# A change to a kernel

A Trainium2 kernel in raw Bass. Each change is traced through the code before it is run; then its result is given, and at the end why.

## The inputs

From the reference program:

~~~python
kernel_name = 'mk_perceiver_d1_seqx_r2_97bf9a'
~~~

The reference program's inputs, by name, type and shape:

~~~text
x: float32 [4, 128, 512]
ctx_1024: float32 [4, 2048, 512]
fside_BxS2_0: float32 [4, 2048]
mask_BxS2_bk0: bool [4, 2048]
L0_xattn_Wq_w: float32 [512, 512]
L0_xattn_Wq_b: float32 [512]
L0_xattn_Wkv_w: float32 [1024, 512]
L0_xattn_Wkv_b: float32 [1024]
L0_xattn_out_w: float32 [512, 512]
L0_xattn_out_b: float32 [512]
L0_attn_Wq: float32 [512, 512]
L0_attn_bq: float32 [512]
L0_attn_Wk: float32 [512, 512]
L0_attn_bk: float32 [512]
L0_attn_Wv: float32 [512, 512]
L0_attn_bv: float32 [512]
L0_attn_Wo: float32 [512, 512]
L0_attn_bo: float32 [512]
L0_ffn_gate_w: float32 [512, 8]
L0_ffn_w1: float32 [8, 512, 2048]
L0_ffn_w2: float32 [8, 2048, 512]
~~~

## The kernel

This version passes the check below. Parts that the changes do not touch are left out, as marked.

~~~python
import math
from contextlib import ExitStack
import concourse.bass as bass
from concourse import mybir
ALU = mybir.AluOpType
ACT = mybir.ActivationFunctionType
AX = mybir.AxisListType
F32 = mybir.dt.float32
F32R = mybir.dt.float32r
BF16 = mybir.dt.bfloat16
I32 = mybir.dt.int32
U8 = mybir.dt.uint8
P = 128
B, T, D = 4, 128, 512
SK = 2048
H, DH = 16, 32
KC = D // P
NCH = SK // P
NJ = B * NCH
STRIPS = P // DH
E, F = 8, 2048
CAP = 2 * T // E
FC = F // P
HALF = D // 2
NQ = F // D
SLOTS = 4
HV = DH + 1
MASKED = 1.0e30
FIRST = NCH - 1
EPS_LN = 1e-5
LO, HI = 1e-7, 1.0 - 1e-7
EXP_LO, EXP_HI = math.exp(LO), math.exp(HI)
SCALE = DH ** -0.5
def decoder_layer(nc, x, ctx_t, key_bias, key_mask, wq, wk, wv, bv, wo, bo, bias_cols,
                  sq, sk, sv, sbv, so, sbo, gate, w1, w2, out):
    with ExitStack() as ctx:
        def sb(name, shape, dt=F32):
            return ctx.enter_context(nc.sbuf_tensor(name, shape, dt))
        def sem(name):
            return ctx.enter_context(nc.semaphore(name))
        att_w = sb("att_w", [P, 8, KC, D])
        wq_s, wk_s, wv_s, wo_s, sq_s, sk_s, sv_s, so_s = (att_w[:, i] for i in range(8))
        ot_s = att_w[:, 6, 0].rearrange("p (k t) -> p k t", k=KC)
        w_hi = sb("w_hi", [P, SLOTS, KC, D], F32R)
        w_lo = sb("w_lo", [P, SLOTS, KC, D], F32R)
        ctx_hi, ctx_lo = w_hi[:, 0, :, 0:P], w_lo[:, 0, :, 0:P]
        x_s = sb("x_s", [P, B, D])
        norm = sb("norm", [P, B, D])
        gcol = sb("gcol", [P, E])
        qk = sb("qk", [P, 2, B, KC, T])
        qt, kt2 = qk[:, 0], qk[:, 1]
        tr_gate = qt
        state = sb("state", [P, B, D])
        total = sb("total", [P, B, H])
        neg_max = sb("neg_max", [P, B, H])
        sums = sb("sums", [P, H])
        cols = sb("cols", [P, 4, KC])
        gate_s = sb("gate_s", [P, KC, E])
        gate_sum = sb("gate_sum", [P, E])
        ones = sb("ones", [P, P])
        ident = sb("ident", [P, P])
        bias3 = sb("bias3", [P, P], BF16)
        ones3 = sb("ones3", [P, P], BF16)
        mc = sb("mc", [P, H])
        negm = sb("negm", [P, H])
        mdiff = sb("mdiff", [P, H])
        alpha = sb("alpha", [P, H])
        norm_c = sb("norm_c", [P, B, H])
        stats = sb("stats", [P, B, 6])
        stats_last = sb("stats_last", [P, 2, 6])
        aggr = sb("aggr", [P, B, 2])
        rstd = sb("rstd", [P, B])
        minus_half = sb("minus_half", [P, B])
        shift = sb("shift", [P, B])
        table = sb("table", [1, 2 * (NJ + 1) + 2], I32)
        gsm = sb("gsm", [P, 4, B * E])
        gred = sb("gred", [P, 4, B])
        top8 = sb("top8", [B * E, 8])
        slot_t = sb("slot_t", [P, B * E])
        iota_s = sb("iota_s", [P, CAP])
        attention = ExitStack()
        def early(name, shape, dt=F32):
            return attention.enter_context(nc.sbuf_tensor(name, shape, dt))
        tr_hi = early("tr_hi", [P, KC, B * T], F32R)
        tr_lo = early("tr_lo", [P, KC, B * T], F32R)
        big_a = early("big_a", [P, H, P])
        ctx_s = early("ctx_s", [P, KC, P])
        kt_s = early("kt_s", [P, KC, P])
        q_now = early("q_now", [P, KC, T])
        values = ExitStack()
        v_s = values.enter_context(nc.sbuf_tensor("v_s", [P, B, H, HV], F32))
        values.close()
        onehot_s = early("onehot_s", [P, B * E * CAP], F32R)
        weighted_s = early("weighted_s", [P, B * E * CAP])
        early("rest_of_v", [P, B * H * HV - 2 * B * E * CAP])
        bv_b = early("bv_b", [P, D])
        bo_b = early("bo_b", [P, D])
        start = ExitStack()
        def first(name, shape, dt=F32):
            return start.enter_context(nc.sbuf_tensor(name, shape, dt))
        mask_s = first("mask_s", [NJ, P], U8)
        kb_s = first("kb_s", [NJ, P])
        kb_m = first("kb_m", [NJ, P])
        kb_3 = first("kb_3", [NJ, 3, P], BF16)
        idx = first("idx", [NJ, 8])
        tri = first("tri", [NJ, NJ])
        slots = first("slots", [NJ, NJ + 1])
        pick = first("pick", [NJ, NJ + 1])
        start.close()
        big_b = early("big_b", [P, H, P])
        attention.close()
        ht_hi = sb("ht_hi", [P, FC, P], F32R)
        ht_lo = sb("ht_lo", [P, FC, P], F32R)
        xin_hi = sb("xin_hi", [P, KC, P], F32R)
        xin_lo = sb("xin_lo", [P, KC, P], F32R)
        x_now = sb("x_now", [P, KC, P])
        h_s = sb("h_s", [P, 2, D])
        y_s = sb("y_s", [P, D])
        y_hi = sb("y_hi", [P, D], F32R)
        y_lo = sb("y_lo", [P, D], F32R)
        back_now = sb("back_now", [P, T], F32R)
        rounded = sb("rounded", [P, B, D], BF16)
        prob_t = ctx_s[0:B * E, 0]
        work = ctx_s[0:B * E, 1:3]
        chosen = kt_s[0:B * E, 0:3]
        norm_hi, norm_lo = (t[:].rearrange("p k n -> p (k n)").rearrange("p (b n) -> p b n", b=B) for t in (tr_hi, tr_lo))
        onehot = onehot_s[:].rearrange("p (b e s) -> p b e s", b=B, e=E)
        weighted = weighted_s[:].rearrange("p (e b s) -> p e b s", b=B, e=E)
        spread = q_now
        of_group = ctx_s[:, 3].rearrange("p (g m) -> p g m", g=KC)
        row_sums = kt_s[:, 3]
        xin = qk[:].rearrange("p i b k t -> p (i b k t)").rearrange("p (k e n) -> p k e n", k=KC, e=E)
        spare = state[:].rearrange("p b d -> p (b d)")
        back = spare[:, 0:E * T].rearrange("p (e t) -> p e t", e=E)
        ps = ctx.enter_context(nc.psum_tensor("ps", [P, 4, 512], F32))
        pk = ctx.enter_context(nc.psum_tensor("pk", [P, 512], F32))
        pv = ctx.enter_context(nc.psum_tensor("pv", [P, 512], F32))
        po = ctx.enter_context(nc.psum_tensor("po", [P, 2, 512], F32))
        banks = [ps[:, 0], ps[:, 1], ps[:, 2], ps[:, 3], pk[:], pv[:], po[:, 0], po[:, 1]]
        gate_total = pv[:, 0:E]
        listed = ps[:, 2]
        def logits_of(b):
            return (po[:, 0] if b == B - 1 else ps[:, 0])[:, b * E:(b + 1) * E]
        rows3 = nc.dram_tensor("rows3", [NJ, 3, P], BF16, kind="Internal").ap()
        in_mask, in_wk, in_wv, in_bo, in_sb, in_gate, in_cols, in_bv = (sem(f"in_{n}") for n in (
            "mask", "wk", "wv", "bo", "sb", "gate", "cols", "bv"))
        in_wq, in_wo, in_sq, in_sk, in_sv, in_so = (sem(f"in_{n}") for n in ("wq", "wo", "sq", "sk", "sv", "so"))
        att_hi_ok = sem("att_hi_ok"); att_lo_ok = sem("att_lo_ok")
        wq_hi_ok = sem("wq_hi_ok"); wq_lo_ok = sem("wq_lo_ok")
        in_x = [sem(f"in_x{b}") for b in range(B)]
        rows_out = sem("rows_out")
        consts = sem("consts")
        act_ok = sem("act_ok"); place_mm = sem("place_mm")
        pick_ok = sem("pick_ok"); table_mm = sem("table_mm"); table_ok = sem("table_ok"); rows_ok = sem("rows_ok")
        ctx_in = sem("ctx_in"); bias_in = sem("bias_in"); ctx_hi_ok = sem("ctx_hi_ok"); ctx_lo_ok = sem("ctx_lo_ok"); k_mm = sem("k_mm"); v_mm = sem("v_mm")
        k_out = sem("k_out"); v_out = sem("v_out"); s_mm = sem("s_mm"); q_staged = sem("q_staged"); q_first = sem("q_first")
        negm_ok = sem("negm_ok"); mdiff_ok = sem("mdiff_ok"); alpha_ok = sem("alpha_ok"); p_ok = sem("p_ok"); pt_mm = sem("pt_mm")
        pt_dve = sem("pt_dve"); pt_act = sem("pt_act"); pv_mm = sem("pv_mm"); ot_out = sem("ot_out"); bt_mm = sem("bt_mm"); summed = sem("summed")
        loop_dve = sem("loop_dve"); total_ok = sem("total_ok")
        var_ok = sem("var_ok"); rstd_ok = sem("rstd_ok"); shift_ok = sem("shift_ok")
        dchain = sem("dchain"); pchain = sem("pchain")
        normed = [sem(f"normed{i}") for i in range(5)]
        normed_fourth = sem("normed_fourth")
        tr_mm = [sem(f"tr_mm{i}") for i in range(5)]
        tr_hi_ok = [sem(f"tr_hi_ok{i}") for i in range(5)]
        tr_lo_ok = [sem(f"tr_lo_ok{i}") for i in range(4)]
        q_mm = sem("q_mm"); q_out = sem("q_out")
        o_mm = sem("o_mm"); o_out = sem("o_out")
        q2_mm = sem("q2_mm"); k2_mm = sem("k2_mm"); v2_mm = sem("v2_mm")
        norm_hi_ok = sem("norm_hi_ok"); norm_lo_ok = sem("norm_lo_ok"); last_lo_ok = sem("last_lo_ok"); last_mm = sem("last_mm"); last_out = sem("last_out"); last_resid = sem("last_resid"); ones_ok = sem("ones_ok"); resid_ok = sem("resid_ok"); first_hi_ok = sem("first_hi_ok"); first_lo_ok = sem("first_lo_ok");  spread_ok = sem("spread_ok")
        q2_act = sem("q2_act"); q2_out = sem("q2_out"); k2_out = sem("k2_out"); v2_out = sem("v2_out")
        s2_mm = sem("s2_mm"); e2_ok = sem("e2_ok"); p2_ok = sem("p2_ok"); pv2_mm = sem("pv2_mm"); pv2_out = sem("pv2_out"); ot2_out = sem("ot2_out"); inv_ok = sem("inv_ok"); inv_mm = sem("inv_mm"); ot_ok = sem("ot_ok")
        o2_mm = sem("o2_mm"); o2_out = sem("o2_out")
        g_mm = sem("g_mm"); gate_mm = sem("gate_mm"); gate_sum_ok = sem("gate_sum_ok"); g_sub = sem("g_sub"); g_exp = sem("g_exp"); g_ok = sem("g_ok"); pt_g = sem("pt_g")
        slot_ok = sem("slot_ok"); slot_mm = sem("slot_mm"); onehot_ok = sem("onehot_ok"); weighted_ok = sem("weighted_ok")
        xin_mm = sem("xin_mm"); xin_dve = sem("xin_dve"); xin_act = sem("xin_act")
        back_mm = sem("back_mm"); back_ok = sem("back_ok")
        raw_in = [sem(f"raw_in{i}") for i in range(2 * NQ)]
        hi_ok = sem("hi_ok"); lo_ok = sem("lo_ok")
        tile_mm = sem("tile_mm")
        x_now_ok = sem("x_now_ok"); second_round = sem("second_round"); xin_staged = sem("xin_staged"); back_staged = sem("back_staged")
        gelu_ok = sem("gelu_ok"); ht_mm = sem("ht_mm"); ht_hi_ok = sem("ht_hi_ok"); ht_lo_ok = sem("ht_lo_ok")
        y_ok = sem("y_ok"); y_hi_ok = sem("y_hi_ok"); y_lo_ok = sem("y_lo_ok"); sc_mm = sem("sc_mm")
        rounded_ok = sem("rounded_ok"); summed_up = sem("summed_up"); res_ok = sem("res_ok"); res_pool = sem("res_pool"); stored = sem("stored")
        SPLITS = ((wv_s, 1, in_wv), (sv_s, 3, in_sv), (wo_s, 2, in_wo), (sq_s, 1, in_sq), (sk_s, 0, in_sk), (so_s, 1, in_so))
        TURN_BANKS = [[6, 7, 5, 3], [4, 4, 0, 7], [5, 4, 1, 2], [4] * 4, [1, 2, 3, 1]]
# ... lines 187 to 205 left out
        def of_batch(tensor, b):
            return tensor[:, :, b * T:(b + 1) * T]
# ... lines 208 to 230 left out
        def _(sp):
# ... lines 232 to 234 left out
            sp.dma_start(ctx_s[:], ctx_t[FIRST]).then_inc(ctx_in, 16)
# ... lines 236 to 239 left out
            def load_chunk(t):
                j = chunk_j(sp, t)
                sp.dma_start(ctx_s[:], ctx_t[bass.ds(j, 1)].rearrange("a p k n -> (a p) k n")).then_inc(ctx_in, 16)
# ... lines 243 to 294 left out
        def _(pool):
# ... lines 296 to 313 left out
            g.iota(iota_s[:], pattern=[[1, CAP]], base=1, channel_multiplier=0,
# ... lines 315 to 350 left out
            for i in range(KC):
                g.tensor_copy(spread[:, i].rearrange("p (j d) -> p j d", d=DH),
                              ident[:].rearrange("p (j d) -> p j d", d=DH)[:, :, i:i + 1].broadcast_to([P, STRIPS, DH])).then_inc(spread_ok, 1)
# ... lines 354 to 362 left out
            for half in range(2):
                now = slice(2 * half, 2 * half + 2)
                pool.wait_ge(onehot_ok, half + 1)
                g.tensor_tensor(weighted.rearrange("p e b s -> p b e s")[:, now], onehot[:, now],
                                by_batch(3)[:, now].unsqueeze(3).broadcast_to([P, 2, E, CAP]), ALU.mult).then_inc(weighted_ok, 1)
            def stage_input(e):
                pool.wait_ge(tile_mm, e * 8 - 4)
                now = xin[:, :, bass.ds(e, 1)].rearrange("p k a n -> p (k a) n")
                g.tensor_copy(x_now[:], now).then_inc(x_now_ok, 1)
                g.tensor_copy(xin_hi[:], now).then_inc(x_now_ok, 1)
# ... lines 373 to 388 left out
        def _(act):
# ... lines 390 to 438 left out
            def split_chunk(t):
                act.wait_ge(ctx_in, t * 16 + 16)
                act.wait_ge(v_mm, t + 1)
                a.copy(ctx_hi, ctx_s[:]).then_inc(ctx_hi_ok, 1)
# ... lines 443 to 584 left out
            def gelu(e, q):
# ... lines 586 to 588 left out
                a.activation(h_s[:, q % 2], (pk, pv)[q % 2][:], ACT.Gelu_apprx_tanh).then_inc(gelu_ok, 1)
# ... lines 590 to 634 left out
        def _(dve):
            v = nc.vector
            links = [0]
            def link(ins):
                ins.then_inc(dchain, 1)
                links[0] += 1
                dve.wait_ge(dchain, links[0])
            def statistics(b, negate=False):
                link(v.bn_stats(stats[:, b], x_s[:, b]))
                link(v.bn_aggr(aggr[:, b], stats[:, b]))
# ... lines 645 to 647 left out
            def negated_mean(b):
                link(v.tensor_scalar(aggr[:, b, 0:1], aggr[:, b, 0:1], -1.0, None, ALU.mult))
# ... lines 650 to 663 left out
            link(v.tensor_scalar(idx[:, 2:3], idx[:, 0:1], float(NCH), None, ALU.is_ge))
            for b in range(2, B):
                link(v.scalar_tensor_tensor(idx[:, 2:3], idx[:, 0:1], float(b * NCH), idx[:, 2:3], ALU.is_ge, ALU.add))
            link(v.scalar_tensor_tensor(idx[:, 1:2], idx[:, 2:3], -float(NCH), idx[:, 0:1], ALU.mult, ALU.add))
            link(v.tensor_scalar(idx[:, 6:7], idx[:, 1:2], float(NCH - 1), None, ALU.is_equal))
# ... lines 669 to 673 left out
            link(v.tensor_reduce(idx[:, 3:4], mask_s[:], AX.X, ALU.max))
# ... lines 675 to 680 left out
            link(v.tensor_copy(idx[:, 4:5], listed[0:NJ, 0:1]))
# ... lines 682 to 695 left out
            def v_evacuate(t):
                dve.wait_ge(v_mm, t + 2)
                v.tensor_tensor(v_s[:, 0].rearrange("p (j g) d -> p j g d", j=STRIPS)[:, :, :, 0:DH],
                                heads(pv[:]), heads(bv_b[:]), ALU.add).then_inc(v_out, 1)
            def split_chunk(t):
                dve.wait_ge(ctx_hi_ok, t + 1)
                v.tensor_tensor(ctx_lo, ctx_s[:], ctx_hi, ALU.subtract).then_inc(ctx_lo_ok, 1)
            def k_evacuate(t):
                dve.wait_ge(k_mm, t + 1)
                v.tensor_tensor(kt_s[:], pk[:].rearrange("p (g k) -> p g k", g=KC),
                                cols[:, 1].unsqueeze(2).broadcast_to([P, KC, P]), ALU.add).then_inc(k_out, 1)
# ... lines 707 to 714 left out
            link(ins)
            split_att(0)
            def queries(c):
                dve.wait_ge(q_mm, c + 1)
                v.tensor_scalar(q_now[:, c], ps[:, c, 0:T], cols[:, 0, c:c + 1], SCALE, ALU.add, ALU.mult).then_inc(q_first, 1)
# ... lines 720 to 737 left out
            def by_head(row):
                return row.rearrange("p (c g) -> p g c", c=STRIPS).unsqueeze(3).broadcast_to([P, KC, STRIPS, DH])
# ... lines 740 to 772 left out
            def reciprocals(first, end):
                now = slice(first, end)
                link(v.tensor_scalar(norm_c[:, now], neg_max[:, now], 0.1 * MASKED, None, ALU.is_lt))
                link(v.tensor_tensor(total[:, now], norm_c[:, now], total[:, now], ALU.mult))
                link(v.reciprocal(total[:, now], total[:, now]))
                link(v.tensor_tensor(norm_c[:, now], norm_c[:, now], total[:, now], ALU.mult))
# ... lines 779 to 860 left out
            def values_out(b):
                dst = v_s[:, b].rearrange("p (j g) d -> p j g d", j=STRIPS)[:, :, :, 0:DH]
                dve.wait_ge(v2_mm, b + 1)
                link(v.tensor_tensor(dst, heads(banks[V2_BANKS[b]]), heads(bv_b[:]), ALU.add))
# ... lines 865 to 871 left out
            for c in range(KC):
                dve.wait_ge(q2_act, c + 1)
                link(v.tensor_scalar(qt[:, :, c], qt[:, :, c], SCALE, LO, ALU.mult, ALU.max))
# ... lines 875 to 902 left out
            def self_bias(b):
                dve.wait_ge(o2_mm, b + 1)
                link(v.tensor_tensor(norm[:, b], banks[OUT_BANKS[b]], bo_b[:], ALU.add))
# ... lines 906 to 909 left out
            def last_output(half):
                now = slice(half * HALF, (half + 1) * HALF)
                dve.wait_ge(last_mm, half + 1)
                v.tensor_tensor(norm[:, B - 1, now], banks[LAST_OUT_BANKS[half]][:, now], bo_b[:, now], ALU.add).then_inc(last_out, 1)
                dve.wait_ge(last_out, 2 * half + 1)
                v.tensor_scalar(norm[:, B - 1, now], norm[:, B - 1, now], LO, HI, ALU.max, ALU.min).then_inc(last_out, 1)
                dve.wait_ge(last_out, 2 * half + 2)
                v.tensor_tensor(x_s[:, B - 1, now], x_s[:, B - 1, now], norm[:, B - 1, now], ALU.add).then_inc(last_resid, 1)
            def last_statistics():
# ... lines 919 to 922 left out
                link(ins)
                link(v.bn_aggr(aggr[:, b], stats_last[:].rearrange("p h s -> p (h s)")))
                negated_mean(b)
                v.tensor_scalar(rstd[:, b:b + 1], aggr[:, b, 1:2], EPS_LN, None, ALU.add).then_inc(var_ok, 1)
            def gate_statistics(b):
                dve.wait_ge(resid_ok, b + 1)
                statistics(b, True)
            clamp_probs(0, 0)
            clamp_probs(0, 1)
            dve.wait_ge(gate_mm, 1)
            v.tensor_copy(gate_sum[:], gate_total).then_inc(gate_sum_ok, 1)
            values_out(B - 1)
            split_first(1, 0)
            inverse_sums(0)
            clamp_probs(1, 0)
            clamp_probs(1, 1)
            normalise(0)
            clamp_probs(2, 0)
            attended_lo(0)
            inverse_sums(1)
            clamp_probs(2, 1)
            normalise(1)
            clamp_probs(3, 0)
            inverse_sums(2)
            attended_lo(1)
            clamp_probs(3, 1)
            self_bias(0)
            normalise(2)
            self_residual(0)
            inverse_sums(3)
            attended_lo(2)
            gate_statistics(0)
            self_bias(1)
            normalise(3)
            self_residual(1)
            attended_lo(3)
            gate_statistics(1)
            self_bias(2)
            self_residual(2)
            last_output(0)
            last_output(1)
            gate_statistics(2)
            last_statistics()
            def centred_logits(b):
                dve.wait_ge(g_mm, b + 1)
                return v.scalar_tensor_tensor(gsm[:, 0, b * E:(b + 1) * E], gate_sum[:], aggr[:, b, 0:1], logits_of(b), ALU.mult, ALU.add)
            dve.wait_ge(g_mm, B - 1)
            dve.wait_ge(gate_sum_ok, 1)
            for b in range(B - 1):
                centred_logits(b)
            link(centred_logits(B - 1))
            dve.wait_ge(rstd_ok, 3 * B)
            def wide(row):
                return row.unsqueeze(2).broadcast_to([P, B, E])
            link(v.tensor_tensor(by_batch(0), by_batch(0), wide(rstd[:]), ALU.mult))
            link(v.tensor_reduce(gred[:, 0], by_batch(0), AX.X, ALU.max))
            v.tensor_tensor(by_batch(1), by_batch(0), wide(gred[:, 0]), ALU.subtract).then_inc(g_sub, 1)
            link(v.memset(chosen[:, 2], 0.0))
            dve.wait_ge(g_exp, 1)
            link(v.tensor_reduce(gred[:, 1], by_batch(2), AX.X, ALU.add))
# ... lines 983 to 990 stand in the diff
                if r == 1:
                    ins.then_inc(second_round, 1)
                    dve.wait_ge(second_round, 1)
                else:
                    link(ins)
                src = work[:, r % 2]
            link(v.tensor_scalar(chosen[:, 0], src, 0.0, None, ALU.is_lt))
            link(v.tensor_tensor_scan(chosen[:, 1], chosen[:, 0], chosen[:, 2], 0.0, ALU.add, ALU.add))
            v.tensor_tensor(chosen[:, 2], chosen[:, 0], chosen[:, 1], ALU.mult).then_inc(slot_ok, 1)
# ... lines 1000 to 1009 stand in the diff
                v.tensor_tensor(first_part(xin_lo, c), gathered(c)[:, :, 0], first_part(xin_hi, c), ALU.subtract).then_inc(first_lo_ok, 1)
            def all_experts(c):
                v.tensor_copy(xin_part(c), gathered(c)).then_inc(xin_dve, 1)
            first_lo(0)
            first_lo(1)
            first_lo(2)
            all_experts(2)
            first_lo(3)
            first_lo(4)
            all_experts(3)
            for c in range(5, 8):
                first_lo(c)
            split_first(3, 1)
            for i in range(2):
                dve.wait_ge(back_mm, i + 1)
                v.tensor_reduce(gcol[:, 4 * i:4 * i + 4], ps[:, i].rearrange("p (e t) -> p e t", e=4), AX.X, ALU.add).then_inc(back_ok, 1)
                v.tensor_scalar(back[:, 4 * i:4 * i + 4].rearrange("p e t -> p (e t)"), ps[:, i], 0.0, None, ALU.is_gt).then_inc(back_ok, 1)
            split_first(2, 3)
            def split_lo(e, i):
                dve.wait_ge(hi_ok, e * 8 + (i + 1))
                v.tensor_tensor(w_lo[:, i % SLOTS], att_w[:, i], w_hi[:, i % SLOTS], ALU.subtract).then_inc(lo_ok, 1)
            def transposed_lo(e, q):
                dve.wait_ge(ht_hi_ok, e * 4 + (q + 1))
                part = slice(q * 4, q * 4 + 4)
                v.tensor_tensor(ht_lo[:, part].rearrange("p c n -> p (c n)"), po[:, 1],
                                ht_hi[:, part].rearrange("p c n -> p (c n)"), ALU.subtract).then_inc(ht_lo_ok, 1)
            def expert(e, more):
                for q in range(NQ):
                    split_lo(e, NQ + q)
                    transposed_lo(e, q)
                if not more:
                    return
                for i in range(SLOTS - 1):
                    split_lo(e + 1, i)
                dve.wait_ge(tile_mm, e * 8 + 8)
                if isinstance(e, int) and e == 0:
                    dve.wait_ge(back_ok, 4)
                else:
                    dve.wait_ge(y_lo_ok, e)
                v.tensor_tensor(y_s[:], po[:, 0], gcol[:, bass.ds(e, 1)].broadcast_to([P, D]), ALU.mult).then_inc(y_ok, 1)
                split_lo(e + 1, SLOTS - 1)
                dve.wait_ge(y_hi_ok, e + 1)
                v.tensor_tensor(y_lo[:], y_s[:], y_hi[:], ALU.subtract).then_inc(y_lo_ok, 1)
            def last_half(half):
                cols = slice(half * HALF, (half + 1) * HALF)
                dve.wait_ge(tile_mm, E * 8 - 3 + half)
                dve.wait_ge(y_lo_ok, E - 1)
                v.tensor_scalar(y_s[:, cols], (po[:, 0], pk)[half][:, 0:HALF], gcol[:, E - 1:E], None, ALU.mult).then_inc(y_ok, 1)
                if half:
                    return
                dve.wait_ge(y_hi_ok, E + half)
                v.tensor_tensor(y_lo[:, cols], y_s[:, cols], y_hi[:, cols], ALU.subtract).then_inc(y_lo_ok, 1)
            expert(0, True)
            with dve.Fori(1, E - 1) as e:
                expert(e, True)
            expert(E - 1, False)
            last_half(0)
            last_half(1)
            for b in range(B):
                dve.wait_ge(rounded_ok, B + b + 1)
                v.tensor_tensor(x_s[:, b, HALF:D], x_s[:, b, HALF:D], rounded[:, b, HALF:D], ALU.add).then_inc(res_ok, 1)
        @block.tensor
        def _(pe):
# ... lines 1073 to 1080 left out
            def k_block(t, g):
                if isinstance(t, int) and t == 0:
                    pe.wait_ge(ctx_in, 16)
                for k in range(KC):
                    ins = mm(pk[:, g * P:(g + 1) * P], wk_s[:, k, g * P:(g + 1) * P], ctx_s[:, k], start=k == 0, stop=k == KC - 1)
                return ins
            def v_project(t, k):
                if k == 0:
                    pe.wait_ge(ctx_lo_ok, t + 1)
                    if not isinstance(t, int) or t > 0:
                        pe.wait_ge(v_out, t)
                for c, w in ((ctx_hi, w_hi), (ctx_hi, w_lo), (ctx_lo, w_hi)):
                    ins = mm(pv[:], c[:, k], w[:, 1, k], start=k == 0 and c is ctx_hi and w is w_hi,
                             stop=k == KC - 1 and c is ctx_lo, skip_group_check=True)
                if k == KC - 1:
                    ins.then_inc(v_mm, 1)
# ... lines 1097 to 1113 left out
            def project_half(slot, dst, half, done):
                now = slice(half * 2 * T, (half + 1) * 2 * T)
                for g in range(KC):
                    cols_g = slice(g * P, (g + 1) * P)
                    ins = product(dst[g][:, now], [(w[:, slot, k, cols_g], t[:, k, now]) for k in range(KC)
# ... lines 1119 to 1121 left out
            def project(slot, b, dst, done):
                now = slice(b * T, (b + 1) * T)
                product(dst, [(t[:, k, now], w[:, slot, k]) for k in range(KC)
                              for w, t in ((w_hi, tr_hi), (w_lo, tr_hi), (w_hi, tr_lo))]).then_inc(done, 1)
            prime(pe, v_mm, s_mm)
            def keep_warm(n):
                for i in range(n):
                    mm(banks[0].rearrange("p (g k) -> p g k", g=KC), ones3[:], ones3[:].unsqueeze(1).broadcast_to([P, KC, P]),
# ... lines 1130 to 1140 left out
            turn_batch(0, 3)
            pe.wait_ge(pick_ok, 1)
            mm(listed[0:1, 0:NJ + 1], idx[:, 0:1], pick[:], start=True, stop=True)
            mm(listed[0:1, NJ + 1:2 * (NJ + 1)], idx[:, 2:3], pick[:], start=True, stop=True)
            mm(listed[0:1, 2 * (NJ + 1):2 * (NJ + 1) + 1], idx[:, 7:8], idx[:, 5:6], start=True, stop=True).then_inc(table_mm, 1)
            pe.wait_ge(in_wk, 16)
            for g in range(KC):
                ins = k_block(0, g)
            ins.then_inc(k_mm, 1)
            last = last_chunk(pe)
            prev = chunk_before_last(pe)
            def scores(t):
                pe.wait_ge(bias_in, t * 64 + 64)
                if isinstance(t, int) and t == 0:
                    pe.wait_ge(q_first, KC)
                else:
                    pe.wait_ge(q_staged, t)
                pe.wait_ge(k_out, t + 1)
                if not isinstance(t, int) or t > 0:
                    pe.wait_ge(pt_dve, t * 3)
                    pe.wait_ge(pt_act, t)
                for c in range(STRIPS):
                    r = slice(c * DH, (c + 1) * DH)
                    mm(ps[:, c].rearrange("p (g k) -> p g k", g=KC), ones3[r], bias3[r].unsqueeze(1).broadcast_to([DH, KC, P]),
                       start=True, stop=False, skip_group_check=True)
                for g in range(KC):
                    for c in range(STRIPS):
                        r = slice(c * DH, (c + 1) * DH)
                        ins = mm(ps[:, c, g * P:(g + 1) * P], q_now[r, g], kt_s[r, g], start=False, stop=True, skip_group_check=True)
                ins.then_inc(s_mm, 1)
            def turn_probs(t, c):
                pe.wait_ge(p_ok, t * 4 + (c + 1))
                for g in range(KC):
                    ins = nc.tensor.transpose(ps[:, c, g * P:(g + 1) * P], big_a[:, c * KC + g], ident[:])
                ins.then_inc(pt_mm, 1)
            def values(t, at_end=False):
                pe.wait_ge(v_out, t + 1)
                pe.wait_ge(pt_dve, t * 3 + (2 if at_end else 3))
                pe.wait_ge(pt_act, t + (2 if at_end else 1))
                if not isinstance(t, int) or t > 0:
                    pe.wait_ge(ot_out, t)
                for g in range(KC):
                    for c in range(STRIPS):
                        h = c * KC + g
                        ins = mm(po[c * DH:(c + 1) * DH, 0, g * P:(g + 1) * P], v_s[:, 0, h, 0:DH], big_b[:, h],
                                 start=True, stop=True, skip_group_check=True)
                ins.then_inc(pv_mm, 1)
            def turn_values(n):
                pe.wait_ge(ot_out, n)
                for g in range(KC):
                    ins = nc.tensor.transpose(po[:, 1, g * P:(g + 1) * P], ot_s[:, g], ident[:])
                ins.then_inc(bt_mm, 1)
            def chunk(t, before, at_end=False):
                k_project(t + 1)
                if before:
                    turn_values(t)
                v_project(t + 1, 0)
                turn_probs(t, 0)
                v_project(t + 1, 1)
                turn_probs(t, 1)
# ... lines 1201 to 1210 stand in the diff
                    ins = mm(banks[g], w[:, 2, k, g * P:(g + 1) * P], t[:, k], start=first and k == 0, stop=end and k == KC - 1,
                             skip_group_check=True)
                return ins
            pe.wait_ge(tr_hi_ok[0], B)
            for g in range(KC):
                pe.wait_ge(wq_hi_ok, g // 2 + 1)
                if g == KC - 1:
                    pe.wait_ge(tr_lo_ok[0], B)
                query_terms(w_hi, tr_hi, g, first=True)
            for g in range(KC):
                query_terms(w_hi, tr_lo, g)
            for g in range(KC):
                pe.wait_ge(wq_lo_ok, g // 2 + 1)
                query_terms(w_lo, tr_hi, g, end=True).then_inc(q_mm, 1)
            pe.wait_ge(att_lo_ok, 1)
            v_project(0, 0)
            v_project(0, 1)
            pe.wait_ge(q_first, 4)
            pe.wait_ge(q_out, 4)
            scores(0)
            for k in range(2, KC):
                v_project(0, k)
            chunk(0, False)
            with pe.Fori(1, prev) as t:
                chunk(t, True)
            chunk(prev, True, at_end=True)
            def cross_project(b):
                pe.wait_ge(tr_lo_ok[1], b + 1)
                project(2, b, banks[CROSS_BANKS[b]], o_mm)
            def values_project(b):
                pe.wait_ge(tr_lo_ok[2], b + 1)
                project(3, b, banks[V2_BANKS[b]], v2_mm)
            pe.wait_ge(tr_lo_ok[1], 1)
            turn_batch(1, 1)
            turn_values(last)
            pe.wait_ge(v_out, last + 1)
            pe.wait_ge(att_lo_ok, 3)
            cross_project(0)
            turn_probs(last, 0)
            turn_probs(last, 1)
            cross_project(1)
            turn_probs(last, 2)
            turn_probs(last, 3)
            turn_batch(2, 0)
            values(last, at_end=True)
            turn_batch(1, 2)
            values_project(0)
            turn_values(last + 1)
            turn_batch(2, 1)
            cross_project(2)
            turn_batch(1, 3)
            values_project(1)
            cross_project(3)
            turn_batch(2, 2)
            pe.wait_ge(att_lo_ok, 4)
            project_half(1, banks[4:8], 0, q2_mm)
            turn_batch(2, 3)
            values_project(2)
            pe.wait_ge(tr_lo_ok[2], B)
            project_half(1, banks[4:8], 1, q2_mm)
# ... lines 1271 to 1309 left out
            def out_project(b):
# ... lines 1311 to 1316 left out
                if b == B - 1:
                    pe.wait_ge(ot_ok, B - 1)
                    now = slice(b * T, (b + 1) * T)
                    for half in range(2):
                        cols_h = slice(half * HALF, (half + 1) * HALF)
                        if half:
                            pe.wait_ge(ot2_out, B)
                        product(banks[LAST_OUT_BANKS[half]][:, cols_h], [(t[:, k, now], w[:, 1, k, cols_h]) for k in range(KC)
                                                                 for w, t in ((w_hi, tr_hi), (w_lo, tr_hi), (w_hi, tr_lo))]).then_inc(last_mm, 1)
                    return
                project(1, b, banks[OUT_BANKS[b]], o2_mm)
            def turn_gate(b):
                if b == 0:
                    pe.wait_ge(e2_ok, 2 * B)
                if b == B - 1:
                    pe.wait_ge(tr_hi_ok[4], 2)
                    for half in range(2):
                        pe.wait_ge(last_resid, half + 1)
                        for k in (2 * half, 2 * half + 1):
                            ins = nc.tensor.transpose(turned_last_gate(half)[:, k], x_s[:, b, k * P:(k + 1) * P], ident[:])
                        ins.then_inc(tr_mm[4], 1)
                    return
                pe.wait_ge(resid_ok, b + 1)
                for k in range(KC):
                    ins = nc.tensor.transpose(turned(4, b)[:, k], x_s[:, b, k * P:(k + 1) * P], ident[:])
                ins.then_inc(tr_mm[4], 1)
            def gate_columns():
                pe.wait_ge(ones_ok, 1)
                for k in range(KC):
                    ins = mm(gate_total, ones[:], gate_s[:, k], start=k == 0, stop=k == KC - 1)
                ins.then_inc(gate_mm, 1)
            def keep_busy(n, bank):
                for i in range(n):
                    mm(banks[bank], w_hi[:, 2, 0, 0:P], w_hi[:, 2, 1], start=True, stop=True, skip_group_check=True)
            def gate_project(b):
                pe.wait_ge(tr_hi_ok[4], b + 1)
                if b == B - 1:
                    pe.wait_ge(ot2_out, B)
                for k in range(KC):
                    if b == B - 1 and k == 2:
                        pe.wait_ge(tr_hi_ok[4], B + 1)
                    ins = mm(logits_of(b), tr_gate[:, b, k], gate_s[:, k], start=k == 0, stop=k == KC - 1)
                ins.then_inc(g_mm, 1)
            pe.wait_ge(in_gate, 16)
            pe.wait_ge(q2_act, 2)
            gate_columns()
            scores2(0)
            pe.wait_ge(q2_act, 1)
            values_project(3)
            scores2(1)
            values2(0)
            scores2(2)
            spread_inverse(0)
            values2(1)
            scores2(3)
            spread_inverse(1)
            values2(2)
            out_project(0)
            spread_inverse(2)
            values2(3)
            out_project(1)
# ... lines 1378 to 1394 stand in the diff
            pe.wait_ge(second_round, 1)
            keep_busy(7, 7)
            pe.wait_ge(slot_ok, 1)
            nc.tensor.transpose(pk[:, 0:B * E], chosen[:, 2], ident[0:B * E, 0:B * E]).then_inc(slot_mm, 1)
            keep_busy(3, 7)
            for c in range(8):
                k, pair = c % 4, c // 4
                if k == 0:
                    pe.wait_ge(onehot_ok, pair + 1)
                    pe.wait_ge(norm_lo_ok, 2 + pair)
                    if pair:
                        pe.wait_ge(last_lo_ok, 1)
                    pe.wait_ge(norm_hi_ok, B)
                for b in (2 * pair, 2 * pair + 1):
                    for part in (norm_hi, norm_lo):
                        ins = mm(banks[GATHER_BANKS[c]][:, (b % 2) * E * CAP:(b % 2 + 1) * E * CAP], part[:, b, k * P:(k + 1) * P],
                                 onehot[:, b].rearrange("p e s -> p (e s)"), start=part is norm_hi, stop=part is norm_lo,
                                 skip_group_check=True)
                ins.then_inc(xin_mm, 1)
            pe.wait_ge(weighted_ok, 2)
            pe.wait_ge(xin_act, 2)
            for e in range(E):
                ins = nc.tensor.transpose(ps[:, e // 4, (e % 4) * T:(e % 4 + 1) * T], weighted[:, e].rearrange("p b s -> p (b s)"), ident[:])
                if e % 4 == 3:
                    ins.then_inc(back_mm, 1)
            def passes(dst, left_hi, left_lo, slot, q, start, cols=slice(0, D)):
                terms = [(l[:, c], r[:, slot, c - q, cols]) for c in range(q, q + KC)
                         for l, r in ((left_hi, w_hi), (left_hi, w_lo), (left_lo, w_hi))]
                for i, (l, r) in enumerate(terms):
                    ins = mm(dst, l, r, start=start and i == 0, stop=i == len(terms) - 1, skip_group_check=True)
                return ins
            def hidden(e, q):
                if isinstance(e, int) and e == 0:
                    if q == 0:
                        pe.wait_ge(first_lo_ok, 8)
                elif q == 0:
                    pe.wait_ge(xin_staged, e)
                if isinstance(e, int) and e == 0:
                    pe.wait_ge(xin_dve, 2)
                pe.wait_ge(lo_ok, (2, 3, 3, 4)[q] if isinstance(e, int) and e == 0 else e * 8 + (q + 1))
                if q >= 2 or not isinstance(e, int):
                    pe.wait_ge(gelu_ok, e * 4 + (q - 1))
                passes((pk, pv)[q % 2][:], xin_hi, xin_lo, q % SLOTS, 0, True).then_inc(tile_mm, 1)
            def turn(e, q):
                pe.wait_ge(gelu_ok, e * 4 + (q + 1))
                if isinstance(e, int) and e == 0 and q == 0:
                    pe.wait_ge(xin_act, 6)
                if q or not isinstance(e, int):
                    pe.wait_ge(ht_lo_ok, e * 4 + q)
                for c in range(KC):
                    ins = nc.tensor.transpose(po[:, 1, c * P:(c + 1) * P], h_s[:, q % 2, c * P:(c + 1) * P], ident[:])
                ins.then_inc(ht_mm, 1)
            def expert_out(e, q):
                pe.wait_ge(lo_ok, e * 8 + (NQ + q + 1))
                pe.wait_ge(ht_lo_ok, e * 4 + (q + 1))
                if q == 0 and not isinstance(e, int):
                    pe.wait_ge(y_ok, e)
                passes(po[:, 0], ht_hi, ht_lo, q % SLOTS, q * KC, q == 0).then_inc(tile_mm, 1)
            def scatter(e):
                pe.wait_ge(back_staged, e + 1)
                pe.wait_ge(y_lo_ok, e + 1)
                first = isinstance(e, int) and e == 0
                for y in (y_hi, y_lo):
                    for b in range(B):
                        r = slice(b * CAP, (b + 1) * CAP)
                        ins = mm(ps[:, b], back_now[r], y[r], start=first and y is y_hi, stop=False, skip_group_check=True)
                ins.then_inc(sc_mm, 1)
            def last_scatter(half):
                cols = slice(half * HALF, (half + 1) * HALF)
                if half:
                    pe.wait_ge(y_ok, E + 1)
                    pe.wait_ge(rounded_ok, B)
                    for b in range(B):
                        r = slice(b * CAP, (b + 1) * CAP)
                        mm(ps[:, b, cols], back[r, E - 1], y_s[r, cols], start=False, stop=False, skip_group_check=True).then_inc(summed_up, 1)
                    return
                pe.wait_ge(back_staged, E)
                pe.wait_ge(y_lo_ok, E)
                for b in range(B):
                    r = slice(b * CAP, (b + 1) * CAP)
                    mm(ps[:, b, cols], back_now[r], y_hi[r, cols], start=False, stop=False, skip_group_check=True)
                    mm(ps[:, b, cols], back_now[r], y_lo[r, cols], start=False, stop=False, skip_group_check=True).then_inc(summed_up, 1)
            def last_out(half, q):
# ... lines 1478 to 1480 left out
                ins = passes((po[:, 0], pk)[half][:, 0:HALF], ht_hi, ht_lo, q % SLOTS, q * KC, q == 0,
# ... lines 1482 to 1524 left out
def kernel(**inputs):
# ... lines 1526 to 1529 left out
    def columns(v):
        return v.reshape(KC, P).T
    kv_w, kv_b = a["L0_xattn_Wkv_w"], a["L0_xattn_Wkv_b"]
    laid = {
# ... lines 1534 to 1537 left out
        "wq": a["L0_xattn_Wq_w"].T,
        "wk": kv_w[:D].T,
        "wv": kv_w[D:].T, "bv": kv_b[D:],
        "wo": a["L0_xattn_out_w"].T, "bo": a["L0_xattn_out_b"],
        "bias_cols": np.stack([columns(v) for v in (a["L0_xattn_Wq_b"], kv_b[:D], a["L0_attn_bq"], a["L0_attn_bk"])], axis=1),
        "sq": a["L0_attn_Wq"].T,
        "sk": a["L0_attn_Wk"].T,
        "sv": a["L0_attn_Wv"].T, "sbv": a["L0_attn_bv"],
        "so": a["L0_attn_Wo"].T, "sbo": a["L0_attn_bo"],
# ... lines 1547 to 1554 left out
    args.append(nc.dram_tensor("out", (B, T, D), F32, kind="ExternalOutput").ap())
# ... lines 1556 to 1558 left out
~~~

## The check

Each version is built for the chip and then run in the instruction-level simulator with its race detector on. The run must end, and the outputs must be finite and agree with the reference within bounds. A version can fail by a data race, a semaphore race, a deadlock, NaN or inf, wrong values, a read of memory that it has not written, or a refusal by the build. The simulator fills memory that was never written with NaN and refuses most reads of bytes that still belong to an earlier tile.

## Change 1, to the kernel above

~~~diff
--- before.py
+++ after.py
@@ -983,8 +983,7 @@
             link(v.reciprocal(gred[:, 2], gred[:, 1]))
             v.tensor_tensor(by_batch(3), by_batch(2), wide(gred[:, 2]), ALU.mult).then_inc(g_ok, 1)
             dve.wait_ge(pt_g, 1)
-            link(v.tensor_copy(prob_t, pv[0:B * E, 0:T]))
-            src = prob_t
+            src = pv[0:B * E, 0:T]
             for r in range(CAP // 8):
                 link(v.max(top8[:], src))
                 ins = v.match_replace(work[:, r % 2], top8[:], src, -1.0)
@@ -1000,10 +999,9 @@
             dve.wait_ge(norm_hi_ok, B)
             v.tensor_tensor(norm_lo[:, B - 1], norm[:, B - 1], norm_hi[:, B - 1], ALU.subtract).then_inc(last_lo_ok, 1)
             dve.wait_ge(slot_mm, 1)
-            link(v.tensor_copy(slot_t[:], pk[:, 0:B * E]))
             for half in range(2):
                 now, rows = slice(2 * half, 2 * half + 2), slice(half * 2 * E, (half + 1) * 2 * E)
-                v.tensor_tensor(onehot[:, now].rearrange("p b e s -> p (b e) s"), slot_t[:, rows].unsqueeze(2).broadcast_to([P, 2 * E, CAP]),
+                v.tensor_tensor(onehot[:, now].rearrange("p b e s -> p (b e) s"), pk[:, rows].unsqueeze(2).broadcast_to([P, 2 * E, CAP]),
                                 iota_s[:].unsqueeze(1).broadcast_to([P, 2 * E, CAP]), ALU.is_equal).then_inc(onehot_ok, 1)
             def first_lo(c):
                 dve.wait_ge(first_hi_ok, c + 1)
@@ -1201,10 +1199,13 @@
                 v_project(t + 1, 2)
                 turn_probs(t, 2)
                 turn_probs(t, 3)
-                v_project(t + 1, 3)
-                scores(t + 1)
                 if at_end:
+                    scores(t + 1)
                     turn_batch(1, 0)
+                    v_project(t + 1, 3)
+                else:
+                    v_project(t + 1, 3)
+                    scores(t + 1)
                 values(t)
             def query_terms(w, t, g, first=False, end=False):
                 for k in range(KC):
@@ -1378,17 +1379,17 @@
             spread_inverse(3)
             turn_gate(0)
             out_project(2)
+            gate_project(0)
             out_project(3)
             turn_gate(1)
             turn_gate(2)
-            gate_project(0)
             turn_gate(3)
             gate_project(1)
             gate_project(2)
             gate_project(3)
             pe.wait_ge(hi_ok, 1)
             pe.wait_ge(ot_ok, B)
-            keep_busy(5, 4)
+            keep_busy(3, 4)
             pe.wait_ge(g_ok, 1)
             nc.tensor.transpose(pv[0:B * E, 0:T], gsm[:, 3], ident[:]).then_inc(pt_g, 1)
             keep_busy(8, 7)
~~~

### Trace

1. The diff, hunk by hunk.
- Hunk 1 (DVE): the copy of `pv[0:B * E, 0:T]` into `prob_t` goes. Round 0 of `max` and `match_replace` reads PSUM bank 5 (`pv`) directly. One `dchain` link goes.
- Hunk 2 (DVE): the copy of `pk[:, 0:B * E]` into `slot_t` goes. The two `is_equal` ops read `pk[:, rows]`, bank 4, directly. Semaphores: `slot_mm`, `onehot_ok`.
- Hunk 3 (PE, `chunk`): with `at_end`, the order becomes `scores(t + 1)`, `turn_batch(1, 0)`, `v_project(t + 1, 3)`. Banks 0 to 5; `s_mm`, `v_mm`, `tr_mm[1]`.
- Hunk 4 (PE): `gate_project(0)` moves ahead of `out_project(3)`, `turn_gate(1)` and `turn_gate(2)`; `keep_busy(5, 4)` becomes `keep_busy(3, 4)`. Bank 0, bank 4; `g_mm`, `tr_hi_ok[4]`.

2. Hunk 1. Writer: `transpose(pv[0:B * E, 0:T], gsm[:, 3], ident[:]).then_inc(pt_g, 1)`, 32 partitions by 128 fp32 columns. `dve.wait_ge(pt_g, 1)` still stands before the first read. CAP = 2·128/8 = 32, so r runs 0 to 3. At r = 0, `max` reads `pv`, and `match_replace` takes `top8` from SBUF and `pv` from PSUM. At r = 1, 2, 3 `src` is `work[:, 0]`, `work[:, 1]`, `work[:, 0]`. Is the operand legal? The Trainium skill, PSUM — Partial Sum Buffer, lets VectorE read PSUM with at most one tensor input from it, and exempts the match-replace pair. One input comes from PSUM here. Does PE touch bank 5 meanwhile? It runs `keep_busy(8, 7)` on bank 7, then `pe.wait_ge(second_round, 1)`. `second_round` rises at r = 1, after `link(ins)` of r = 0 has completed the last `pv` read. Bank 5 is free by then.

3. The link removed in hunk 1. `links[0]` is counted while tracing, so the `dchain` waits stay consistent. The removed wait also covered completion of the DVE op before it, the `g_ok` product into `gsm[:, 3]`. `pt_g` follows `pe.wait_ge(g_ok, 1)`, so that completion is still implied. `prob_t` has no other printed reader.

4. Hunk 2, legality and first read. The transpose writes `pk[:, 0:32]` on 128 partitions and raises `slot_mm`. `rows` is 0:16 for half 0 and 16:32 for half 1, inside the written columns. The other input `iota_s` is SBUF, so again one PSUM input. `dve.wait_ge(slot_mm, 1)` remains.

5. Hunk 2, later writers of bank 4. Before the change, the linked copy finished every `pk` read before `onehot_ok` reached 1. Now `onehot_ok` = 1 marks only the read of columns 0:16; the read of columns 16:32 ends at `onehot_ok` = 2. PE after the transpose runs `keep_busy(3, 7)` on bank 7, then the gather loop:
- c = 0: pair 0, waits `onehot_ok` ≥ 1, `norm_lo_ok` ≥ 2, `norm_hi_ok` ≥ 4, then writes `banks[GATHER_BANKS[0]]`, columns 0:256 for b = 0 and 256:512 for b = 1.
- c = 1 to 3: no wait.
- c = 4: waits `onehot_ok` ≥ 2. From here to c = 7 bank 4 is safe.

Does one of `GATHER_BANKS[0:4]` equal 4? If so, a matmul writes columns 16:32 while the half 1 op may still read them: a data race. No printed wait of c = 0 follows that op: `last_lo_ok` is raised before it, and is waited on only at pair 1. `GATHER_BANKS` is defined in lines left out. The step stays open. One bound exists: eight gathers run with no evacuation wait inside the loop, so each needs its own bank, and bank 4 is among the eight. It falls either in pair 0 or in pair 1. The later `hidden(0, 0)` write of `pk` waits `first_lo_ok` ≥ 8, the last of which is raised by a DVE op whose gather followed `onehot_ok` = 2.

6. Hunk 3, waits. For ordinary trips (t = 0, and 1 to prev − 1) the order is unchanged. At t = prev, `scores(last)` waits `bias_in`, `q_staged` ≥ last, `k_out` ≥ last + 1, `pt_dve` ≥ 3·last and `pt_act` ≥ last. Can any of these need `v_mm` from the delayed `v_project(last, 3)`? That increment brings `v_mm` to last + 2, counting the primed 1, which `v_evacuate(last)` waits for. `k_out` follows `k_mm` from `k_project(last)` at the chunk's start; the `pt` counts follow `turn_probs(prev, ·)`, all issued earlier. A cycle arises only if DVE issues `v_evacuate(last)` before the ops that `scores(last)` or `turn_batch(1, 0)` need. The DVE order stands in lines left out. `values(prev)` waits `v_out` ≥ prev + 1, from the previous chunk's evacuation.

7. Hunk 3, banks. The `pv` group is open from k = 0 until `stop` at k = 3. A `start=True` write into bank 5 inside that window would clear its written-bits and the k = 3 terms would overwrite the sum. `scores` writes `ps[:, 0..3]`. `TURN_BANKS[1][0]` is 4, so by that table `turn_batch(1, 0)` writes `pk`. It came after `scores` and its `k_out` wait before, and still does. The group in bank 5 is left intact. `w_hi[:, 1]` and `ctx_hi` are read later than before; `pe.wait_ge(v_out, last + 1)` still follows in program order.

8. Hunk 4, the move. `gate_project(0)` waits `tr_hi_ok[4]` ≥ 1, which follows `tr_mm[4]` from `turn_gate(0)`, issued earlier. A cycle needs ACT to place that copy behind work from `out_project(3)`, `turn_gate(1)` or `turn_gate(2)`; the ACT order is left out. The write is `ps[:, 0][:, 0:8]` with `start` at k = 0. Is bank 0 still in use? `TURN_BANKS[4]` is [1, 2, 3, 1], so the batch turns use other banks. `OUT_BANKS`, `LAST_OUT_BANKS` and `turned_last_gate` are left out. If `out_project(2)` or `(3)` used bank 0, the logits would collide with them. The move also drops the ordering through `resid_ok` ≥ 2 and ≥ 3; `resid_ok` ≥ 1 remains through `turn_gate(0)`, and it follows `normalise(2)` but precedes `inverse_sums(3)`. The write of `tr_gate[:, 0]` does not move. `g_mm` still rises in order 0 to 3.

9. `keep_busy(3, 4)` issues fewer dummy matmuls, with no semaphore attached and the same bank.

10. Weighing. No printed line shows a certain fault. Two suspicions stay open on unprinted tables: the gather write against the half 1 read of `pk` (step 5) and the earlier write to bank 0 (step 8). The first would show as a data race, the second as a data race or as wrong values. A deadlock from steps 6 or 8 ranks below them. The riskiest new access is `pk[:, 16:32]` read at half 1. `pe.wait_ge(onehot_ok, pair + 1)` closes it only if bank 4 belongs to pair 1. On the printed lines the forecast is a pass, with modest confidence and a data race as the likeliest alternative.

Verdict before the run: it passes the check (chance of passing: 55 in 100).

### Result

The version failed with a data race.

~~~text
PsumBankConflict: PSUM bank conflict (core 0): PE WRITE(pk) and the earlier DVE READ(pk) both use PSUM bank 4, partitions 0-31, and nothing orders them: the earlier instruction is DVE instruction #380 and engine PE is only synchronized with DVE instructions through #379.
Prior Instruction I-1969 : DVE TensorTensor out=[dt.float32r@onehot_s_set+512:[[1024, 128], [1, 512]]] in=[dt.float32@pk_set+16:[[512, 128], [1, 16], [0, 32]], dt.float32@iota_s_set:[[32, 128], [0, 16], [1, 32]]] op=AluOpType.is_equal  update:S[onehot_ok]++1
Current Instruction I-3437 :  PE Matmult out=[dt.float32@pk_set:[[512, 128], [1, 256]]] in=[dt.float32r@onehot_s_set:[[1024, 128], [1, 256]], dt.float32r@tr_hi_set+256:[[2048, 128], [1, 128]]] start_tensor_calc=True stop_tensor_calc=False tile_size=(128, 128) tile_position=(0, 0) 
~~~

## Trying a fix

Step 5 found this fault. DVE #380 is the half 1 `is_equal` reading `pk` from column 16; PE is synchronized only through #379. Operand offset 256 and columns 0:256 name gather c = 2, b = 0, so bank 4 lies in pair 0 and needs `onehot_ok` ≥ 2.

~~~diff
--- before.py
+++ after.py
@@ -1407,4 +1407,6 @@
                         pe.wait_ge(last_lo_ok, 1)
                     pe.wait_ge(norm_hi_ok, B)
+                if GATHER_BANKS[c] == 4:
+                    pe.wait_ge(onehot_ok, 2)
                 for b in (2 * pair, 2 * pair + 1):
                     for part in (norm_hi, norm_lo):
~~~

The new wait stands before the first gather matmul into bank 4, and `onehot_ok` reaches 2 only when the half 1 read has completed. Both DVE ops precede anything that needs a gather, so no cycle arises. The run had already passed the moved `gate_project(0)` and chunk order without a report. A later fault or a wrong value could still be hidden, but little points to one. Chance of passing: 90 in 100.

The patched version passed the check.

The pass confirms that ordering the bank 4 gather after the second `is_equal` read closes the race; it does not test any hunk alone, and the patched version was not run on a chip. This cures the fault. It gives up only the overlap of gathers c = 2 and c = 3 with that read; from c = 4 on the loop already waited for it. The direct reads of `pv` and `pk` both stay. The `pv` reads need no such wait, as `second_round` already orders the later gathers after them.

## Why change 1 failed

The rule that decides the case is in the Trainium skill, PSUM — Partial Sum Buffer: two engines must not use one bank × quadrant without a semaphore ordering them. In the original kernel `link(v.tensor_copy(slot_t[:], pk[:, 0:B * E]))` finished the only DVE read of the slots in bank 4 before either `is_equal` op issued, so `onehot_ok` ≥ 1 was enough.

A chip would be harmed if the two overlap (not run): that page gives `PSUM_COLLISION` with mostly wrong data for the reader, and an early matmul overwrites slot numbers still to be read.

The trace in hindsight. Step 5 described this race and asked "Does one of `GATHER_BANKS[0:4]` equal 4?", then left it: "The step stays open." Step 10 forecast a pass although that was safe "only if bank 4 belongs to pair 1", which nothing had shown.

The table is left out, but printed waits point to the answer. `hidden` waits `pe.wait_ge(xin_dve, 2)` for e = 0 before `passes((pk, pv)[q % 2][:], xin_hi, xin_lo, ...)`. In the printed lines `xin_dve` is raised only by `all_experts(2)` and `all_experts(3)`, which copy `gathered(c)` into `xin_part(c)`, likely part of `xin`, which `hidden` does not read. The wait therefore likely frees `pk` and `pv`, placing gathers 2 and 3, both in pair 0, in those banks. Step 5 cited only the `first_lo_ok` wait of `hidden` and missed this one.

The suspicions of steps 6 and 8 concern moves that the patched version keeps; the simulator reported no fault there.

To carry over. When a staging copy out of PSUM is removed and several later ops read the bank directly, check that the next access to that bank by another engine is ordered after the last reader, not only after the first. Where the bank table is not at hand, infer it from the waits that guard the bank's next reuse.
